# A change to a kernel

A Trainium2 kernel in raw Bass. Each change is traced through the code before it is run; then its result is given, and at the end why.

## The inputs

From the reference program:

~~~python
kernel_name = 'mk_sandwich_d2_jaxref_r8_c09c84'
~~~

The reference program's inputs, by name, type and shape:

~~~text
L0_attn_x: float32 [16, 512, 128]
L0_attn_w_qkv: float32 [3072, 128]
L0_attn_w_out: float32 [128, 1024]
L0_ffn_centroids: float32 [8, 128]
L0_ffn_ln_g: float32 [128]
L0_ffn_ln_b: float32 [128]
L0_ffn_w1: float32 [8, 128, 512]
L0_ffn_b1: float32 [8, 512]
L0_ffn_w2: float32 [8, 512, 128]
L0_ffn_b2: float32 [8, 128]
L1_attn_Wqkv: float32 [128, 384]
L1_attn_bqkv: float32 [384]
L1_attn_Wout: float32 [128, 128]
L1_attn_bout: float32 [128]
L1_ffn_W1: float32 [128, 512]
L1_ffn_b1: float32 [512]
L1_ffn_quantum_phases: float32 [512]
L1_ffn_quantum_weights_real: float32 [512]
L1_ffn_quantum_weights_imag: float32 [512]
L1_ffn_W2: float32 [512, 128]
L1_ffn_b2: float32 [128]
~~~

## The kernel

This version passes the check below. Parts that the changes do not touch are left out, as marked.

~~~python
from collections import namedtuple
from contextlib import ExitStack
import numpy as np
import concourse.bass as bass
from concourse import mybir
F32 = mybir.dt.float32
F32R = mybir.dt.float32r
BF16 = mybir.dt.bfloat16
I32 = mybir.dt.int32
ALU = mybir.AluOpType
ACT = mybir.ActivationFunctionType
AX_X = mybir.AxisListType.X
# ... lines 13 to 16 left out
def l0_attention(nc, x_in, w_l0, wo_l0, rope_l0, masks_q, masks_k, ident_in, x1, mean, comb1):
    NB, T, C = x_in.shape
# ... lines 19 to 29 left out
    SCALE = HD ** -0.5
    x_v = x_in.rearrange("b (t p) c -> b p t c", p=128)
    with ExitStack() as ctx:
        def sb(name, shape, dt=F32):
            return ctx.enter_context(nc.sbuf_tensor("a_" + name, shape, dt))
        def ps(name, shape):
            return ctx.enter_context(nc.psum_tensor("a_" + name, shape, F32))
        def sem(name):
            return ctx.enter_context(nc.semaphore("a_" + name))
# ... lines 39 to 44 left out
        ident = sb("ident", [128, 128])
# ... lines 46 to 71 left out
        comb = sb("comb", [128, NT])
# ... lines 73 to 83 left out
        loaded = sem("loaded")
# ... lines 85 to 166 left out
        def program(engine, step):
# ... lines 168 to 180 left out
        def _(sp):
            sp.dma_start(xpre[:], x_v[0]).then_inc(xpre_in, 16)
            sp.dma_start(ident[:], ident_in).then_inc(ident_loaded, 16)
            sp.dma_start(w_whole, w_l0).then_inc(w_loaded, 16)
            sp.dma_start(rope[:], rope_l0).then_inc(loaded, 16)
            sp.dma_start(mq[:], masks_q).then_inc(loaded, 16)
            sp.dma_start(mk[:], masks_k).then_inc(loaded, 16)
            sp.dma_start(wo_sb[:], wo_l0).then_inc(loaded, 16)
# ... lines 189 to 210 left out
        def _(pool):
# ... lines 212 to 215 left out
            def factors(b):
                pool.wait_ge(stats1, b + 1)
                nc.gpsimd.tensor_tensor(comb[:], ve[:], neg_half[:], ALU.pow).then_inc(comb_ready, 1)
            def sum_factors(b):
                pool.wait_ge(sum_stats, b + 1)
                nc.gpsimd.tensor_tensor(comb1[:, bass.ds(NT * b, NT)], ve3[:], neg_half[:], ALU.pow).then_inc(sum_step, 1)
# ... lines 222 to 226 left out
            pool.wait_ge(loaded, 16 * NLOADS)
# ... lines 228 to 248 left out
        def _(act):
            def turned(b, k, use, bank):
# ... lines 251 to 253 left out
                nc.scalar.copy(turn[:], proj[bank][:, 0:T]).then_inc(copied, 1)
                act.wait_ge(copied, use + 1)
                nc.scalar.copy(xnT_hi[k][:], turn[:]).then_inc(xnT_hi_ready, 1)
            def v_copy(k, n, use, bank):
                t, half = divmod(n, VH // HALF)
                act.wait_ge(proj_done, use + 1)
                nc.scalar.copy(v_sb[k][:, t, half * HALF:(half + 1) * HALF], proj[bank][:]).then_inc(copied, 1)
            act.wait_ge(ident_loaded, 16)
            nc.scalar.copy(identb[:], ident[:]).then_inc(identb_ready, 1)
            turned(0, 0, 0, 0)
            act.wait_ge(w_loaded, 16)
            nc.scalar.copy(w_hi[:], w_whole).then_inc(w_hi_ready, 1)
# ... lines 266 to 268 left out
            def projected(b, k, s, before, left):
# ... lines 270 to 272 left out
                for side, what in enumerate("qk"):
                    use, bank = use_of(b, k, s, what)
                    act.wait_ge(proj_done, use + 1)
                    nc.scalar.copy(raw[s % 2][:, side, :], proj[bank][:, 0:T]).then_inc(copied, 1)
            def rounded(n, s):
# ... lines 278 to 280 left out
                nc.scalar.copy(qB[s % 2][:], qT[s % 4][:]).then_inc(round_done, 1)
                act.wait_ge(add_done, 2 * n + 2)
                nc.scalar.copy(kB[s % 2][:, WIN:WIN + T], kT[s % 4][:]).then_inc(round_done, 1)
            def exponentials(m, sm):
                if sm % 2 == 0 and not (isinstance(m, int) and m < 4):
                    act.wait_ge(av_done, m - 2)
                for h in range(2):
# ... lines 288 to 290 left out
                    for c in range(2):
                        rows = slice(64 * c, 64 * c + 64)
                        nc.scalar.activation(dst[rows, :, 64 * c:64 * c + HB], src[rows], ACT.Exp,
                                             scale=SCALE).then_inc(exp_done, 1)
            def step(b, k, s, before, left):
# ... lines 296 to 302 left out
                if due(s, COPY_Y, before, left):
# ... lines 304 to 307 left out
                    nc.scalar.copy(ysb[:].rearrange("p t c -> p (t c)"), y_ps[:]).then_inc(y_copied, 1)
# ... lines 309 to 317 left out
        def _(dve):
# ... lines 319 to 330 left out
            def normalised(b):
                dve.wait_ge(comb_ready, b + 1)
                for t in range(NT):
                    ins = nc.vector.tensor_scalar(xpre[:, t, :], xpre[:, t, :], mv1[:, t, 0:1], comb[:, t:t + 1],
                                                  ALU.subtract, ALU.mult)
                ins.then_inc(xn_ready, 1)
            def turned_low(b, k):
                dve.wait_ge(xnT_hi_ready, b + 1)
                nc.vector.tensor_tensor(xnT_lo[k][:], turn[:], xnT_hi[k][:], ALU.subtract).then_inc(xnT_ready, 1)
# ... lines 340 to 343 left out
            nc.vector.tensor_tensor(w_lo[:], w_whole, w_hi[:], ALU.subtract).then_inc(w_ready, 1)
            dve.wait_ge(loaded, 16 * NLOADS)
# ... lines 346 to 357 left out
            def output(b):
                dve.wait_ge(rstd2_ready, b + 1)
                for t in range(NT):
                    ins = nc.vector.tensor_scalar(ysb[:, t, :], ysb[:, t, :], mv2[:, t, 0:1],
                                                  rstd2[:, t:t + 1], ALU.subtract, ALU.mult)
# ... lines 363 to 365 left out
                nc.vector.tensor_tensor(x1[:, bass.ds(NT * b, NT), :], ysb[:], xres[:], ALU.add).then_inc(x1_ready, 1)
            def sum_statistics(b):
# ... lines 368 to 371 left out
                for t in range(NT):
                    ins = nc.vector.bn_stats(st3[:, t, :], x1[:, NT * b + t, :])
# ... lines 374 to 380 left out
                nc.vector.tensor_scalar(mean[:, bass.ds(NT * b, NT)], mv3[:, :, 0], 1.0, None, ALU.mult)
# ... lines 382 to 433 left out
        def _(pe):
            def transposes(b, bank):
                pe.wait_ge(xn_ready, b + 1)
                for t in range(NT):
                    ins = nc.tensor.transpose(proj[bank][:, t * 128:(t + 1) * 128], xpre[:, t, :], ident[:])
                ins.then_inc(proj_done, 1)
            def value(k, n, bank, before_last=None):
                t, half = divmod(n, VH // HALF)
# ... lines 442 to 472 left out
            pe.wait_ge(loaded, 16 * NLOADS)
# ... lines 474 to 576 left out
                if maxima:
                    max_scores((s - LAG_MAX) % PAIRS)
                if s == TURN_X % PAIRS and formed(b, "xn", s):
                    transposes(b + 1, bank_of(b, k, s, "xn"))
                if shifted:
                    shifted_scores((s - LAG_EXP) % PAIRS)
                    shifts(n - LAG_EXP, (s - LAG_EXP) % PAIRS)
                if s % 2 == 1 and alive(LAG_SUM, before, left):
                    quad, chunk = quad_of(b, s, LAG_SUM)
                    pe.wait_ge(exp_done, 8 * quad + 8)
                    if before >= LAG_SUM + 2:
                        pe.wait_ge(norm_done, 2 * quad)
                    sums(chunk % 2)
                if s % 2 == 0 and alive(LAG_HEAD, before, left):
                    quad, chunk = quad_of(b, s, LAG_HEAD)
                    pe.wait_ge(rden_done, quad + 1)
                    if chunk == 0:
                        use, _ = use_of(b if s >= LAG_HEAD else b - 1, k if s >= LAG_HEAD else 1 - k, V_FIRST - 1, "v")
                        pe.wait_ge(copied, use + 1)
                    weighted_values(chunk, k if s >= LAG_HEAD else 1 - k, chunk % 2, 0)
            program(pe, step)
def routing(nc, x1, pos, pos_parts, placed, mean, comb, cent_t, ln_g, ln_b, ident_in, ones_in, before_in, spare_in, sorted_x):
    _, TILES, C = x1.shape
    E = cent_t.shape[1]
    CAP = TILES * 128 // E
    G4 = 4
    DIGITS = 8
    TIES = 3
    EARLY = E // 2
    with ExitStack() as ctx:
        def sb(name, shape, dt=F32):
            return ctx.enter_context(nc.sbuf_tensor("b_" + name, shape, dt))
        def ps(name, shape):
# ... lines 610 to 616 stand in the diff
        ones = sb("ones", [128, 128], BF16)
        before = sb("before", [128, 128], BF16)
        spare = sb("spare", [128, TILES])
        away = sb("away", [128, TILES])
        part = sb("part", [128, TILES])
        zz = [sb(f"zz{k}", [128, G4, C]) for k in range(2)]
        nT = [sb(f"nT{k}", [128, G4 * 128]) for k in range(2)]
        score = sb("score", [128, E, TILES])
        sign = sb("sign", [128, E, TILES], I32)
        key = sb("key", [128, E, TILES], I32)
        half_i = sb("half_i", [128, E, TILES], I32)
        half_j = sb("half_j", [128, E, TILES], I32)
        hi1 = sb("hi1", [128, E, TILES])
        lo1 = sb("lo1", [128, E, TILES])
        free = sb("free", [128, TILES])
        place = sb("place", [128, TILES])
        a1 = sb("a1", [128, TILES])
        b1 = sb("b1", [128, TILES])
        eq = sb("eq", [128, TILES])
        above = sb("above", [128, TILES])
        above2 = sb("above2", [128, TILES])
        tied = sb("tied", [128, TILES], BF16)
        taken = sb("taken", [128, TILES], BF16)
        run = sb("run", [128, TILES])
        rank = sb("rank", [128, TILES])
        junk = sb("junk", [128, TIES, TILES])
        junk3 = sb("junk3", [128, TIES])
        steps = sb("steps", [128, DIGITS, TIES])
        first = sb("first", [128, TIES])
        base = sb("base", [128, 1])
        thr = [sb(f"thr{k}", [128, 1]) for k in range(2)]
        tries = sb("tries", [128, TIES])
        tries_base = sb("tries_base", [128, TIES])
        count = sb("count", [128, TIES - 1], BF16)
        signs = sb("signs", [128, 1], BF16)
        junk_s = sb("junk_s", [128, TILES])
        minus_half = sb("minus_half", [128, 128], BF16)
        halves = sb("halves", [128, 1], BF16)
        digit = sb("digit", [128, 1])
        need = [sb(f"need{k}", [128, 1]) for k in range(3)]
        one_col = sb("one_col", [128, TILES])
        tp = [ps(f"tp{k}", [128, 512]) for k in range(2)]
        sp_ps = [ps(f"sp{k}", [128, 512]) for k in range(2)]
        tot = [ps(f"tot{k}", [128, 512]) for k in range(2)]
        pre_ps = ps("pre", [128, 512])
        all_ps = ps("all", [128, 512])
        loaded = sem("loaded")
        zz_ready = sem("zz_ready")
# ... lines 665 to 670 stand in the diff
        signs_ready = sem("signs_ready")
        set_ready = sem("set_ready")
        tot_ready = sem("tot_ready")
        tied_ready = sem("tied_ready")
        rank_ready = sem("rank_ready")
        early_ready = sem("early_ready")
        part_step = sem("part_step")
        NLOADS = 7
        CNT = 2 * DIGITS + 2
# ... lines 680 to 697 stand in the diff
            sp.dma_start(ones[:], ones_in).then_inc(loaded, 16)
            sp.dma_start(before[:], before_in).then_inc(loaded, 16)
            sp.dma_start(spare[:], spare_in).then_inc(loaded, 16)
        @block.gpsimd
        def _(pool):
            pool.wait_ge(early_ready, 1)
            for t in range(TILES):
                pool.indirect_dma_start(out=sorted_x,
                                        out_offset=bass.IndirectOffsetOnAxis(ap=pos_parts[0][:, t:t + 1], axis=0),
                                        in_=x1[:, t, :], in_offset=None).then_inc(placed[0], 16)
# ... lines 708 to 719 stand in the diff
                    nc.scalar.activation(junk_s[:], values, ACT.Sign, bias=tries[:, TIES - 1:TIES], scale=-1.0,
                                         accum_out=signs[:]).then_inc(signs_ready, 1)
                act.wait_ge(signs_ready, 2 * DIGITS * e + n + 1)
            with act.Fori(0, E - 1) as e:
                for d in range(DIGITS):
                    signed(a1[:], e, d, 1 + 3 * d if d else 2)
                for d in range(DIGITS):
                    signed(b1[:], e, DIGITS + d, 3 * (DIGITS + 1 + d) if d else 3 * DIGITS + 4)
# ... lines 728 to 753 stand in the diff
                nc.tensor.matmul(all_ps[:, 0:TILES], ones[:], flags[:], start=True, stop=True).then_inc(rank_ready, 1)
            with pe.Fori(0, E - 1) as e:
                for n in range(CNT):
                    tot_n = tot[n % 2]
                    if n % (DIGITS + 1) < DIGITS:
                        nc.tensor.matmul(tot_n[:, 2:3], ones[:], halves[:], start=True, stop=True,
                                         skip_group_check=True)
                        pe.wait_ge(cnt_ready, CNT * e + n + 1)
                        nc.tensor.matmul(tot_n[:, 0:2], ones[:], count[:], start=False, stop=True,
                                         skip_group_check=True)
                        pe.wait_ge(signs_ready, 2 * DIGITS * e + n - n // (DIGITS + 1) + 1)
                        nc.tensor.matmul(tot_n[:, 2:3], minus_half[:], signs[:], start=False, stop=True,
                                         skip_group_check=True).then_inc(tot_ready, 1)
                    else:
                        pe.wait_ge(cnt_ready, CNT * e + n + 1)
                        nc.tensor.matmul(tot_n[:, 0:2], ones[:], count[:], start=True, stop=True,
                                         skip_group_check=True).then_inc(tot_ready, 1)
                ranks(tied, 2 * e + 1)
                ranks(taken, 2 * e + 2)
            ranks(taken, 2 * (E - 1) + 1)
        @block.vector
        def _(dve):
            chained = [0]
            def link(ins):
# ... lines 778 to 783 stand in the diff
            nc.vector.memset(one_col[:], 1.0)
            nc.vector.memset(need[0][:], float(CAP))
            nc.vector.memset(count[:], 0.0)
            nc.vector.memset(halves[:], TILES / 2.0)
            for d in range(DIGITS):
                for k in range(TIES):
                    nc.vector.memset(steps[:, d, k:k + 1], (k + 1) * 4.0 ** d - (0.5 if k == TIES - 1 else 0.0))
            for k in range(TIES):
# ... lines 792 to 815 stand in the diff
            nc.vector.tensor_scalar(half_i[:], key[:], 16, 0xffff, ALU.arith_shift_right, ALU.bitwise_and)
            link(nc.vector.tensor_scalar(half_j[:], key[:], 0xffff, None, ALU.bitwise_and))
            nc.vector.tensor_scalar(hi1[:], half_i[:], 1.0, None, ALU.add)
            link(nc.vector.tensor_scalar(lo1[:], half_j[:], 1.0, None, ALU.add))
            assert chained[0] == DONE
            done = DONE
            def expert(e, last):
                step = [0]
                def link(ins):
                    step[0] += 1
                    ins.then_inc(chain, 1)
                    dve.wait_ge(chain, PER * e + done + step[0])
                totals = [0]
                def total(ins):
                    totals[0] += 1
                    ins.then_inc(cnt_ready, 1)
                    tot_n = tot[(totals[0] - 1) % 2]
                    return tot_n, lambda: dve.wait_ge(tot_ready, CNT * e + totals[0])
                def search(values, needed, thr):
                    nc.vector.memset(thr[:], 1.0)
                    link(nc.vector.tensor_copy(tries[:], first[:]))
                    for d in reversed(range(DIGITS)):
                        for k in range(TIES - 1):
                            ins = nc.vector.tensor_scalar(junk[:, k, :], values, tries[:, k:k + 1], None, ALU.is_ge,
                                                          ALU.add, accum_out=count[:, k:k + 1])
                        tot_n, wait_total = total(ins)
                        dve.wait_ge(chain, PER * e + done + step[0])
                        if d:
                            nc.vector.tensor_scalar(tries_base[:], steps[:, d - 1, :], thr[:], None, ALU.add)
                        wait_total()
                        link(nc.vector.tensor_scalar(junk3[:], tot_n[:, 0:TIES], needed[:], None, ALU.is_ge,
                                                     ALU.add, accum_out=digit[:]))
                        if d:
                            ins = nc.vector.scalar_tensor_tensor(tries[:], digit[:].to_broadcast([128, TIES]),
# ... lines 850 to 857 left out
                def ranked(flags_done, n):
# ... lines 859 to 861 left out
                    link(nc.vector.tensor_tensor(run[:], run[:], all_ps[:, 0:TILES], ALU.subtract))
# ... lines 863 to 866 left out
                else:
# ... lines 868 to 873 left out
                    link(nc.vector.tensor_tensor(need[1][:], need[0][:], tot_n[:, 0:1], ALU.subtract))
# ... lines 875 to 879 left out
                    nc.vector.tensor_tensor(need[2][:], need[1][:], tot_n[:, 0:1], ALU.subtract)
# ... lines 881 to 889 left out
                nc.vector.tensor_tensor(free[:], free[:], taken[:], ALU.subtract)
# ... lines 891 to 895 left out
            with dve.Fori(0, EARLY) as e:
                expert(e, False)
            dve.wait_ge(loaded, 16 * NLOADS)
# ... lines 899 to 901 left out
            with dve.Fori(EARLY, E - 1) as e:
                expert(e, False)
            expert(E - 1, True)
            nc.vector.tensor_copy(pos[:], place[:])
            part_link(3, nc.vector.tensor_tensor(away[:], place[:], spare[:], ALU.add))
            part_link(4, nc.vector.tensor_tensor(part[:], away[:], part[:], ALU.subtract))
            nc.vector.tensor_copy(pos_parts[1][:], part[:])
def expert_ffn(nc, x1, late_pos, placed, sorted_x, w1_d, b1_d, w2_d, b2_d, ln_g, ln_b, ident_in, sorted_out):
    _, TILES, C = x1.shape
    N = TILES * 128
    E, _, F = w1_d.shape
# ... lines 913 to 917 left out
    assert N // E == 2 * CH
# ... lines 919 to 922 left out
    with ExitStack() as ctx:
        def sb(name, shape, dt=F32):
            return ctx.enter_context(nc.sbuf_tensor("c_" + name + "_", shape, dt))
        def ps(name, shape):
            return ctx.enter_context(nc.psum_tensor("c_" + name + "_", shape, F32))
        def sem(name):
            return ctx.enter_context(nc.semaphore("c_" + name))
        gamma = sb("gamma", [128, 1])
        beta = sb("beta", [128, 1])
        ident = sb("ident", [128, 128])
# ... lines 933 to 942 left out
        zz = [sb(f"zz_{k}", [128, NT, C]) for k in range(2)]
# ... lines 944 to 958 left out
        loaded = sem("loaded")
# ... lines 960 to 978 left out
        def chunks(engine, one):
            for u in range(U):
                one(0, u, u == 0, False)
            with engine.Fori(1, TURNS - 1) as i:
                for u in range(U):
                    one(i, u, False, False)
            for u in range(U):
                one(TURNS - 1, u, False, True)
        block = ctx.enter_context(nc.Block())
        @block.sync
        def _(sp):
# ... lines 990 to 994 left out
            sp.dma_start(ident[:], ident_in).then_inc(loaded, 16)
            sp.wait_ge(placed[0], 16 * TILES)
            sp.dma_start(xs[0][:], x_v[0]).then_inc(xs_in[0], 16)
            sp.dma_start(gamma[:], ln_g).then_inc(loaded, 16)
            sp.dma_start(beta[:], ln_b).then_inc(loaded, 16)
# ... lines 1000 to 1023 left out
        def _(pool):
# ... lines 1025 to 1032 left out
            def late(first, many):
                for t in range(first, first + many):
                    pool.indirect_dma_start(out=sorted_x,
                                            out_offset=bass.IndirectOffsetOnAxis(ap=late_pos[:, t:t + 1], axis=0),
                                            in_=x1[:, t, :], in_offset=None).then_inc(placed[1], 16)
# ... lines 1038 to 1056 left out
        def _(act):
            def turn_in(c, k):
                act.wait_ge(turned, c + 1)
                nc.scalar.activation(hT[k % 2][:], in_ps[k % 2][:], ACT.Identity, bias=beta[:],
                                     scale=gamma[:]).then_inc(hT_ready, 1)
            act.wait_ge(loaded, 16 * 3)
            turn_in(0, 0)
            def second(c, u):
                act.wait_ge(y_done, c + 1)
                nc.scalar.activation(yT[:], y_ps[u % 2][:], ACT.Identity, bias=b2[u // 2][:]).then_inc(yT_ready, 1)
            def one(i, u, first, last):
                c = U * i + u
                w = u // 2
                if u % 2 == 0:
                    act.wait_ge(w_in[w], 64 * (i + 1))
                for f in range(NF):
                    act.wait_ge(h_done, NF * c + f + 1)
                    nc.scalar.activation(gT[u % 2][:, f, :], h_ps[f % 2][:], ACT.Gelu_apprx_tanh,
                                         bias=b1[w][:, f:f + 1]).then_inc(gelu_done, 1)
                    if f == 1 and not first:
                        second(c - 1, (u - 1) % U)
                    if f == 2 and not (last and u == U - 1):
                        turn_in(c + 1, u + 1)
            chunks(act, one)
            second(U * TURNS - 1, U - 1)
        @block.vector
        def _(dve):
# ... lines 1084 to 1100 left out
            def normalised(c, k):
                dve.wait_ge(factors_ready, c + 1)
                for t in range(NT):
                    last = nc.vector.tensor_scalar(zz[k % 2][:, t, :], xs[k][:, t, :], mv[k][:, t, 0:1],
                                                   factor[k][:, 1, t:t + 1], ALU.subtract, ALU.mult)
                last.then_inc(zz_ready, 1)
            def plain(c, k):
                dve.wait_ge(factors_ready, c + 1)
                for t in range(NT):
                    nc.vector.tensor_scalar(z[k][:, t, :], xs[k][:, t, :], mv[k][:, t, 0:1],
                                            factor[k][:, 0, t:t + 1], ALU.subtract, ALU.mult)
# ... lines 1112 to 1131 left out
            def output(c, u):
                dve.wait_ge(rstd2_ready, c + 1)
                for t in range(NT):
                    ins = nc.vector.tensor_scalar(resn[:, t, :], res[:, t, :], mv2[:, t, 0:1], rstd2[:, t:t + 1],
                                                  ALU.subtract, ALU.mult)
# ... lines 1137 to 1139 left out
            def one(i, u, first, last):
                c = U * i + u
                if not first:
                    output_statistics(c - 1, (u - 1) % U)
                if not (last and u >= U - 2):
                    statistics(c + 2, i + (u + 2) // U, (u + 2) % U)
                if not first:
                    output(c - 1, (u - 1) % U)
                if not (last and u >= U - 2):
                    dve.wait_ge(turned, c + 1)
                    normalised(c + 2, (u + 2) % U)
                if not (last and u == U - 1):
                    plain(c + 1, (u + 1) % U)
            chunks(dve, one)
# ... lines 1154 to 1156 left out
        def _(pe):
            def turn_in(c, k):
                pe.wait_ge(zz_ready, c + 1)
                for t in range(NT):
                    last = nc.tensor.transpose(in_ps[k % 2][:, t * 128:(t + 1) * 128], zz[k % 2][:, t, :], ident[:])
                last.then_inc(turned, 1)
            pe.wait_ge(loaded, 16 * 3)
# ... lines 1164 to 1170 left out
            def turn_back(c, u):
# ... lines 1172 to 1174 left out
                for t in range(NT):
                    ins = nc.tensor.transpose(back_ps[u % 2][:, t * 128:(t + 1) * 128],
                                              yT[:, t * 128:(t + 1) * 128], ident[:])
                ins.then_inc(back_done, 1)
            def one(i, u, first, last):
                c = U * i + u
                w = u // 2
                if u % 2 == 0:
                    pe.wait_ge(w_in[w], 64 * (i + 1))
                pe.wait_ge(hT_ready, c + 1)
                for f in range(NF):
                    if f >= 2 or not first:
                        pe.wait_ge(gelu_done, NF * c + f - 1)
                    nc.tensor.matmul(h_ps[f % 2][:], w1[w][:, f * 128:(f + 1) * 128], hT[u % 2][:],
                                     start=True, stop=True).then_inc(h_done, 1)
                    if f == 1 and not first:
                        second(c - 1, (u - 1) % U)
                    if f == 2 and not first:
                        turn_back(c - 1, (u - 1) % U)
                    if f == 2 and not (last and u == U - 1):
                        turn_in(c + 1, u + 1)
            chunks(pe, one)
            second(U * TURNS - 1, U - 1)
            turn_back(U * TURNS - 1, U - 1)
def l1_attention(nc, x, pos, sorted_rows, mean, rstd, wqk_d, wv_d, bqk_d, bv_d, wo_d, bo_d, rope_d, ident_in):
    _, TILES, C = x.shape
# ... lines 1201 to 1232 left out
    with ExitStack() as ctx:
        def sb(name, shape, dt=F32):
            return ctx.enter_context(nc.sbuf_tensor("d_" + name + "_", shape, dt))
        def ps(name, shape):
            return ctx.enter_context(nc.psum_tensor("d_" + name + "_", shape, F32))
        def sem(name):
            return ctx.enter_context(nc.semaphore("d_" + name))
# ... lines 1240 to 1247 left out
        ident = sb("ident", [128, 128])
        zz = sb("zz", [128, NT, C])
# ... lines 1250 to 1285 left out
        loaded = sem("loaded")
# ... lines 1287 to 1325 left out
        def turns(engine, step):
            for s in range(STAT_IN, 2 * STEPS):
                b, n = divmod(s, STEPS)
# ... lines 1329 to 1332 left out
            for s in range(STEPS * (NB - 2), STEPS * NB + LAST + 1):
                b, n = divmod(s, STEPS)
# ... lines 1335 to 1384 left out
        def _(sp):
            for dst, src in ((ident, ident_in), (wqk, wqk_d), (bqk, bqk_d), (rope, rope_d), (wv, wv_d),
                             (wo, wo_d), (bv, bv_d.to_broadcast([128, C])), (bo, bo_d.to_broadcast([128, C]))):
                sp.dma_start(dst[:], src).then_inc(loaded, 16)
# ... lines 1389 to 1419 left out
        def _(pool):
            def gather(group, tiles):
                for t in tiles:
                    pool.indirect_dma_start(out=x[:, t, :], out_offset=None, in_=sorted_rows,
                                            in_offset=bass.IndirectOffsetOnAxis(ap=pos[:, t:t + 1], axis=0)
# ... lines 1425 to 1452 left out
            def rests(e, side):
                pool.wait_ge(part1, 2 * e.n + side + 1)
                nc.gpsimd.tensor_tensor(rest[side][:], whole[side][:], part[side][:, 0, :],
                                        ALU.subtract).then_inc(rest_ready, 1)
            def third_parts(e, side):
                pool.wait_ge(part2, 2 * e.n + side + 1)
                nc.gpsimd.tensor_tensor(part[side][:, 2, :], rest[side][:], part[side][:, 1, :],
                                        ALU.subtract).then_inc(part3, 1)
            def step(turn, n):
# ... lines 1462 to 1497 left out
                if e is not None:
                    pool.wait_ge(yn_ready, 2 * e.n + 2)
                    rows = x[:, bass.ds(NT * e.n, NT), :]
                    nc.gpsimd.tensor_tensor(rows, yn[:], rows, ALU.add).then_inc(x_done, 1)
                e = of(turn, n, ROOT_SUM)
                if e is not None:
                    pool.wait_ge(var3_ready, e.n + 1)
                    nc.gpsimd.tensor_tensor(rstd[:, bass.ds(NT * e.n, NT)], ve3[:], neg_half[:],
# ... lines 1506 to 1509 left out
        def _(act):
            act.wait_ge(loaded, 16 * NLOADS)
            def exponentials(turn, n):
                g, r = divmod(n, UNITS)
                kt, pair = divmod(r, 2)
# ... lines 1515 to 1520 left out
            def read(what, e):
# ... lines 1522 to 1524 left out
                if what == "turn_in":
                    if not first:
                        act.wait_ge(t_formed, t_done_by("v", earlier(e)))
                    nc.scalar.copy(zT[:], bank[:]).then_inc(t_read, 1)
                if what[0] == "q":
# ... lines 1530 to 1532 left out
                    nc.scalar.activation(prod[:, c, :], bank[:], ACT.Identity, bias=bqk[:, c:c + 1]).then_inc(t_read, 1)
                if what == "v":
                    if not first:
                        act.wait_ge(v_ready, e.n)
                    nc.scalar.copy(v_raw[:].rearrange("p t c -> p (t c)"), bank[:]).then_inc(t_read, 1)
                if what == "att":
                    nc.scalar.copy(attT[:], bank[:]).then_inc(t_read, 1)
                if what == "y":
                    if not first:
                        act.wait_ge(yn_ready, 2 * e.n)
                    nc.scalar.copy(yb[:].rearrange("p t c -> p (t c)"), bank[:]).then_inc(t_read, 1)
            def step(turn, n):
# ... lines 1545 to 1550 left out
                for g in range(NG):
                    e = of(turn, n, UNITS * g + COPY_OUT)
                    if e is not None:
# ... lines 1554 to 1558 left out
                        nc.scalar.copy(oE[:], o_ps[:]).then_inc(oe_done, 1)
                for side in range(2):
                    e = of(turn, n, FIRST_PART[side])
                    if e is not None:
# ... lines 1563 to 1565 left out
                        nc.scalar.copy(part[side][:, 0, :], whole[side][:]).then_inc(part1, 1)
                    e = of(turn, n, SECOND_PART[side])
                    if e is not None:
                        act.wait_ge(rest_ready, 2 * e.n + side + 1)
                        nc.scalar.copy(part[side][:, 1, :], rest[side][:]).then_inc(part2, 1)
            turns(act, step)
        @block.vector
        def _(dve):
# ... lines 1574 to 1586 left out
            def normalised(e, half):
# ... lines 1588 to 1591 left out
                for t in range(2 * half, 2 * half + 2):
                    ins = nc.vector.tensor_scalar(zz[:, t, :], x[:, NT * e.n + t, :], mv1[e.k][:, t, 0:1],
                                                  rstd1[e.k][:, t:t + 1], ALU.subtract, ALU.mult)
                if half:
                    ins.then_inc(zz_ready, 1)
            def maximum(e, unit):
                g, r = divmod(unit, UNITS)
                pair, qt = divmod(r, NT)
# ... lines 1600 to 1619 left out
            def output(e, half):
# ... lines 1621 to 1624 left out
                for t in range(2 * half, 2 * half + 2):
                    ins = nc.vector.tensor_scalar(yn[:, t, :], yb[:, t, :], mv2[:, t, 0:1], rstd2[:, t:t + 1],
                                                  ALU.subtract, ALU.mult)
                ins.then_inc(yn_ready, 1)
            def own_steps(turn, n):
# ... lines 1630 to 1677 left out
                if e is not None:
# ... lines 1679 to 1681 left out
                    nc.vector.tensor_scalar(mean[:, bass.ds(NT * e.n, NT)], mv3[:, :, 0], 1.0, None, ALU.mult)
# ... lines 1683 to 1694 left out
            dve.wait_ge(loaded, 16 * NLOADS)
# ... lines 1696 to 1698 left out
        def _(pe):
# ... lines 1700 to 1707 left out
            def turn_in(e):
                pe.wait_ge(zz_ready, e.n + 1)
                for t in range(NT):
                    ins = nc.tensor.transpose(t_bank("turn_in", e)[:, t * 128:(t + 1) * 128], zz[:, t, :], ident[:])
# ... lines 1712 to 1721 left out
            def turn_out(e, g):
                pe.wait_ge(oe_done, NG * e.n + g + 1)
                for t in range(NT):
                    ins = nc.tensor.transpose(s_bank(f"out{g}", e)[:, 0, t * 128:(t + 1) * 128],
                                              oE[:, t * 128:(t + 1) * 128], ident[:])
                ins.then_inc(s_formed, 1)
            def turn_attention(e):
                pe.wait_ge(att_ready, e.n + 1)
                for t in range(NT):
                    ins = nc.tensor.transpose(t_bank("att", e)[:, t * 128:(t + 1) * 128], att[:, t, :], ident[:])
# ... lines 1732 to 1738 left out
            def scores(e, unit):
                g, r = divmod(unit, UNITS)
                pair, qt = divmod(r, NT)
                hp = 2 * g + pair
                if unit == 0:
                    pe.wait_ge(stacked[e.k], 16 * NSTACK * (e.half + 1))
                s_room(unit, e)
                for a in range(2):
                    rows = slice(64 * a, 64 * a + ROWS)
                    nc.tensor.matmul(s_bank(unit, e)[:, a, :], qs[e.k][rows, hp, qt * 128:(qt + 1) * 128],
                                     ks[e.k][rows, hp, :], start=True, stop=True).then_inc(s_formed, 1)
            def shifted(e, n):
                g, r = divmod(n, UNITS)
                kt, pair = divmod(r, 2)
# ... lines 1753 to 1775 left out
            def step(turn, n):
# ... lines 1777 to 1781 left out
                if e is not None:
                    scores(e, unit)
# ... lines 1784 to 1808 left out
            pe.wait_ge(loaded, 16 * NLOADS)
# ... lines 1810 to 1812 left out
def l1_ffn(nc, x, mean, rstd, w1_d, b1_d, phase_d, real_d, imag_d, w2_d, b2_d, ident_in, out):
    _, TILES, C = x.shape
# ... lines 1815 to 1817 left out
    F = w1_d.shape[1]
# ... lines 1819 to 1821 left out
    INV = 1.0 / (2 * np.pi)
# ... lines 1823 to 1826 left out
    TURN = 6.283185
    LAG_Y = 3
    out_v = out.rearrange("(n t p) c -> n p t c", p=128, t=NT)
    with ExitStack() as ctx:
        def sb(name, shape, dt=F32):
            return ctx.enter_context(nc.sbuf_tensor("e_" + name + "_", shape, dt))
        def ps(name, shape):
            return ctx.enter_context(nc.psum_tensor("e_" + name + "_", shape, F32))
        def sem(name):
            return ctx.enter_context(nc.semaphore("e_" + name))
# ... lines 1837 to 1844 left out
        ident = sb("ident", [128, 128])
# ... lines 1846 to 1856 left out
        zz = [sb(f"zz{k}", [128, NT, C]) for k in range(U)]
# ... lines 1858 to 1876 left out
        loaded = sem("loaded")
# ... lines 1878 to 1899 left out
        def chunks(engine, one):
            for c in range(2 * U):
                one(c, c // U, c % U, c, NCH - c)
            with engine.Fori(2, TURNS - 1) as i:
                for u in range(U):
                    one(U * i + u, i, u, NCH, NCH)
            for u in range(U):
                one(NCH - U + u, TURNS - 1, u, NCH, U - u)
        block = ctx.enter_context(nc.Block())
        @block.sync
        def _(sp):
            for dst, src in ((ident, ident_in), (w1, w1_d), (phase, phase_d), (b1, b1_d), (real, real_d), (imag, imag_d),
                             (b2, b2_d), (w2, w2_d.rearrange("(f p) c -> p f c", p=128))):
                sp.dma_start(dst[:], src).then_inc(loaded, 16)
            with sp.Fori(0, TURNS) as i:
# ... lines 1915 to 1921 left out
        def _(pool):
# ... lines 1923 to 1932 left out
            def sums(c, k, stores):
# ... lines 1934 to 1936 left out
                nc.gpsimd.tensor_tensor(xo[k][:], yn[k][:], x[:, bass.ds(NT * c, NT), :], ALU.add).then_inc(x_ready, 1)
            def one(c, turn, k, before, left):
                if before >= 1:
                    scaling(c - 1, 1 - k)
                if before >= 2:
                    sums(c - 2, k, turn - 1 if before >= 2 * U else None)
            chunks(pool, one)
# ... lines 1944 to 1947 left out
        def _(act):
            act.wait_ge(angles, 1)
            nc.scalar.activation(sine[:], theta[:], ACT.Sin, scale=TURN)
            nc.scalar.activation(cosine[:], quarter[:], ACT.Sin, scale=TURN).then_inc(sines, 1)
# ... lines 1952 to 1954 left out
            def rows(c, k):
# ... lines 1956 to 1958 left out
                for t in range(NT):
                    ins = nc.scalar.activation(yn[k][:, t, :], y_ps[k][:, t * C:(t + 1) * C], ACT.Identity,
                                               bias=shift2[k][:, t:t + 1], scale=rstd2[k][:, t:t + 1])
# ... lines 1962 to 1964 left out
            def angle(c, f):
                act.wait_ge(h_done, NF * c + f + 1)
                nc.scalar.activation(near[f][:], h_ps[f][:], ACT.Identity, bias=offset[:, f:f + 1],
                                     scale=0.1 * INV).then_inc(near_ready, 1)
            def sin(c, f):
                act.wait_ge(frac_ready, NF * c + f + 1)
                nc.scalar.activation(sn[f % 2][:], frac[f % 2][:], ACT.Sin, bias=offset_angle[:, f:f + 1],
                                     scale=TURN).then_inc(sin_ready, 1)
            def relu(c, k, f):
# ... lines 1974 to 1976 left out
                nc.scalar.activation(gT[k][:, f, :], pre[f % 2][:], ACT.Relu, bias=b1[:, f:f + 1]).then_inc(relu_done, 1)
            def one(c, turn, k, before, left):
                for f in range(NF):
                    angle(c, f)
                    if f >= 1:
                        sin(c, f - 1)
                    elif before >= 1:
                        sin(c - 1, NF - 1)
                    if f >= 2:
                        relu(c, k, f - 2)
                    elif before >= 1:
                        relu(c - 1, 1 - k, NF + f - 2)
                    if f == 1 and before >= 2:
                        rows(c - 2, k)
                    if f == 2 and left > 1:
                        turn_in(c + 1, 1 - k)
            chunks(act, one)
# ... lines 1994 to 1999 left out
        def _(dve):
# ... lines 2001 to 2005 left out
            def normalised(c, k):
                if not (isinstance(c, int) and c < U):
                    dve.wait_ge(turned, c - 1)
                for t in range(NT):
                    n = NT * c + t
                    ins = nc.vector.tensor_scalar(zz[k][:, t, :], x[:, n, :], mean[:, bass.ds(n, 1)],
                                                  rstd[:, bass.ds(n, 1)], ALU.subtract, ALU.mult)
# ... lines 2013 to 2015 left out
            dve.wait_ge(loaded, 16 * NLOADS)
            link(nc.vector.tensor_scalar(kk[:], phase[:], INV, MAGIC, ALU.mult, ALU.add))
            link(nc.vector.tensor_scalar(kk[:], kk[:], MAGIC, None, ALU.subtract))
# ... lines 2019 to 2022 left out
            link(nc.vector.tensor_scalar(kk[:], red[1][:], MAGIC, MAGIC, ALU.add, ALU.subtract))
            link(nc.vector.tensor_tensor(theta[:], red[1][:], kk[:], ALU.subtract))
            link(nc.vector.tensor_scalar(quarter[:], theta[:], 0.25, None, ALU.add))
            link(nc.vector.tensor_scalar(whole[:], quarter[:], MAGIC, MAGIC, ALU.add, ALU.subtract))
            nc.vector.tensor_tensor(quarter[:], quarter[:], whole[:], ALU.subtract).then_inc(angles, 1)
# ... lines 2028 to 2050 left out
            def fraction(c, f):
                dve.wait_ge(near_ready, NF * c + f + 1)
                nc.vector.scalar_tensor_tensor(frac[f % 2][:], h_ps[f][:], 0.1 * INV, near[f][:], ALU.mult,
                                               ALU.subtract).then_inc(frac_ready, 1)
# ... lines 2055 to 2060 left out
            def one(c, turn, k, before, left):
                for f in range(NF):
                    fraction(c, f)
                    if f >= 1:
                        combine(c, f - 1)
                    elif before >= 1:
                        combine(c - 1, NF - 1)
                    if f == 1 and left > U:
                        normalised(c + U, k)
                    if f == NF - 1 and before >= 1:
                        statistics(c - 1, 1 - k)
            chunks(dve, one)
# ... lines 2073 to 2075 left out
        def _(pe):
            def turn_in(c, k):
# ... lines 2078 to 2080 left out
                for t in range(NT):
                    ins = nc.tensor.transpose(in_ps[:, t * 128:(t + 1) * 128], zz[k][:, t, :], ident[:])
                ins.then_inc(turned, 1)
            pe.wait_ge(loaded, 16 * NLOADS)
# ... lines 2085 to 2104 left out
            def one(c, turn, k, before, left):
                for f in range(NF):
                    hidden(c, k, f)
                    if f >= LAG_Y:
                        second(c, k, f - LAG_Y)
                    elif before >= 1:
                        second(c - 1, 1 - k, NF + f - LAG_Y)
                    if f == 1 and left > 1:
                        turn_in(c + 1, 1 - k)
            chunks(pe, one)
            for f in range(NF - LAG_Y, NF):
                second(NCH - 1, 1, f)
def program(nc, a, out, B, T, C):
    TILES = B * T // 128
    sorted_x = nc.dram_tensor("sorted_x", (2 * B * T, C), F32).ap()
    sorted_x2 = nc.dram_tensor("sorted_x2", (B * T, C), F32).ap()
    with ExitStack() as ctx:
# ... lines 2122 to 2125 left out
        mean = ctx.enter_context(nc.sbuf_tensor("mean", [128, TILES], F32))
        comb = ctx.enter_context(nc.sbuf_tensor("comb", [128, TILES], F32))
        rstd = ctx.enter_context(nc.sbuf_tensor("rstd", [128, TILES], F32))
        l0_attention(nc, a["x"], a["l0_w"], a["l0_wo"], a["l0_rope"], a["l0_masks_q"], a["l0_masks_k"], a["ident"], x,
                     mean, comb)
        routing(nc, x, pos, pos_parts, placed, mean, comb, a["centroids"], a["ln_g"], a["ln_b"], a["ident"], a["ones"],
                a["before"], a["spare"], sorted_x)
        expert_ffn(nc, x, pos_parts[1], placed, sorted_x, a["e_w1"], a["e_b1"], a["e_w2"], a["e_b2"], a["ln_g"], a["ln_b"], a["ident"], sorted_x2)
        l1_attention(nc, x, pos, sorted_x2, mean, rstd, a["l1_wqk"], a["l1_wv"], a["l1_bqk"], a["l1_bv"], a["l1_wo"], a["l1_bo"],
                     a["l1_rope"], a["ident"])
        l1_ffn(nc, x, mean, rstd, a["f_w1"], a["f_b1"], a["f_phase"], a["f_real"], a["f_imag"], a["f_w2"], a["f_b2"],
               a["ident"], out)
# ... lines 2138 to 2155 left out
def l1_constants(T, heads, head_dim):
# ... lines 2157 to 2161 left out
    scale = head_dim ** -0.5
    return np.stack([cos2 * scale, sin2 * scale, cos2, sin2], axis=1).astype(np.float32)
# ... lines 2164 to 2176 left out
def kernel(L0_attn_x, L0_attn_w_qkv, L0_attn_w_out, L0_ffn_centroids, L0_ffn_ln_g, L0_ffn_ln_b, L0_ffn_w1, L0_ffn_b1,
# ... lines 2178 to 2191 left out
    B, T, C = x.shape
    bf = ml_dtypes.bfloat16
    give("x", x)
    give("ident", np.eye(128, dtype=np.float32))
# ... lines 2196 to 2204 left out
    E, _, F = np.asarray(L0_ffn_w1).shape
# ... lines 2206 to 2209 left out
    give("e_b1", np.asarray(L0_ffn_b1).reshape(E, F // 128, 128).transpose(0, 2, 1))
    give("e_w2", np.asarray(L0_ffn_w2))
    give("e_b2", np.asarray(L0_ffn_b2).reshape(E, C, 1))
# ... lines 2213 to 2230 left out
~~~

## The check

Each version is built for the chip and then run in the instruction-level simulator with its race detector on. The run must end, and the outputs must be finite and agree with the reference within bounds. A version can fail by a data race, a semaphore race, a deadlock, NaN or inf, wrong values, a read of memory that it has not written, or a refusal by the build. The simulator fills memory that was never written with NaN and refuses most reads of bytes that still belong to an earlier tile.

## Change 1, to the kernel above

~~~diff
--- before.py
+++ after.py
@@ -610,7 +610,8 @@
             return ctx.enter_context(nc.psum_tensor("b_" + name, shape, F32))
         def sem(name):
             return ctx.enter_context(nc.semaphore("b_" + name))
-        cent = sb("cent", [128, E])
+        cent = sb("cent", [128, 32])
+        scT = [sb(f"scT{k}", [128, 512]) for k in range(2)]
         gamma = sb("gamma", [128, 1])
         beta = sb("beta", [128, 1])
         ident = sb("ident", [128, 128])
@@ -665,6 +666,8 @@
         zz_turned = sem("zz_turned")
         nT_ready = sem("nT_ready")
         sc_done = sem("sc_done")
+        sc_out = sem("sc_out")
+        sc_turned = sem("sc_turned")
         sc_kept = sem("sc_kept")
         chain = sem("chain")
         cnt_ready = sem("cnt_ready")
@@ -680,18 +683,11 @@
         PER = 6 * DIGITS + 14
         DONE = 5
         GROUPS = TILES // G4
-        def groups(engine, one):
-            for m in range(4):
-                one(m, m % 2)
-            with engine.Fori(2, GROUPS // 2) as i:
-                for k in range(2):
-                    one(2 * i + k, k)
-        def at_least(m, n):
-            return not isinstance(m, int) or m >= n
+        QUARTETS = GROUPS // 4
         block = ctx.enter_context(nc.Block())
         @block.sync
         def _(sp):
-            sp.dma_start(cent[:], cent_t).then_inc(loaded, 16)
+            sp.dma_start(cent[:, 0:E], cent_t).then_inc(loaded, 16)
             sp.dma_start(gamma[:], ln_g).then_inc(loaded, 16)
             sp.dma_start(beta[:], ln_b).then_inc(loaded, 16)
             sp.dma_start(ident[:], ident_in).then_inc(loaded, 16)
@@ -708,12 +704,20 @@
         @block.scalar
         def _(act):
             act.wait_ge(loaded, 16 * NLOADS)
-            def one(m, k):
+            def scores_out(q):
+                act.wait_ge(sc_done, 4 * q + 4)
+                if q >= 2:
+                    act.wait_ge(sc_turned, q - 1)
+                nc.scalar.copy(scT[q % 2][:], sp_ps[q % 2][:]).then_inc(sc_out, 1)
+            for m in range(GROUPS):
                 act.wait_ge(zz_turned, m + 1)
-                if at_least(m, 2):
+                if m >= 2:
                     act.wait_ge(sc_done, m - 1)
-                nc.scalar.activation(nT[k][:], tp[k][:], ACT.Identity, bias=beta[:], scale=gamma[:]).then_inc(nT_ready, 1)
-            groups(act, one)
+                nc.scalar.activation(nT[m % 2][:], tp[m % 2][:], ACT.Identity, bias=beta[:],
+                                     scale=gamma[:]).then_inc(nT_ready, 1)
+                if m % 4 == 0 and m >= 4:
+                    scores_out(m // 4 - 1)
+            scores_out(QUARTETS - 1)
             def signed(values, e, n, link):
                 act.wait_ge(chain, PER * e + DONE + link)
                 with nc.allow_low_precision(reason="whole numbers up to 64"):
@@ -728,26 +732,36 @@
         @block.tensor
         def _(pe):
             pe.wait_ge(loaded, 16 * NLOADS)
-            def scores(m, k):
+            pe.wait_ge(set_ready, 1)
+            def scores(m):
+                q, g = divmod(m, 4)
                 pe.wait_ge(nT_ready, m + 1)
-                if at_least(m, 2):
-                    pe.wait_ge(sc_kept, m - 1)
-                for t in range(G4):
-                    ins = nc.tensor.matmul(sp_ps[k][:, t * E:(t + 1) * E], nT[k][:, t * 128:(t + 1) * 128], cent[:],
-                                           start=True, stop=True)
-                ins.then_inc(sc_done, 1)
-            def one(m, k):
+                if g == 0 and q >= 2:
+                    pe.wait_ge(sc_out, q - 1)
+                nc.tensor.matmul(sp_ps[q % 2][32 * g:32 * (g + 1), :], cent[:], nT[m % 2][:], start=True,
+                                 stop=True, tile_position=(0, 32 * g)).then_inc(sc_done, 1)
+            def scores_turned(q):
+                pe.wait_ge(sc_out, q + 1)
+                if q >= 2:
+                    pe.wait_ge(sc_kept, q - 1)
+                for u in range(G4):
+                    ins = nc.tensor.transpose(tot[q % 2][:, u * 128:(u + 1) * 128], scT[q % 2][:, u * 128:(u + 1) * 128],
+                                              ident[:])
+                ins.then_inc(sc_turned, 1)
+            for m in range(GROUPS):
                 pe.wait_ge(zz_ready, m + 1)
-                if at_least(m, 2):
+                if m >= 2:
                     pe.wait_ge(nT_ready, m - 1)
                 for t in range(G4):
-                    ins = nc.tensor.transpose(tp[k][:, t * 128:(t + 1) * 128], zz[k][:, t, :], ident[:])
+                    ins = nc.tensor.transpose(tp[m % 2][:, t * 128:(t + 1) * 128], zz[m % 2][:, t, :], ident[:])
                 ins.then_inc(zz_turned, 1)
-                if at_least(m, 1):
-                    scores(m - 1, 1 - k)
-            groups(pe, one)
-            scores(GROUPS - 1, 1)
-            pe.wait_ge(set_ready, 1)
+                if m >= 1:
+                    scores(m - 1)
+                if m % 4 == 1 and m >= 5:
+                    scores_turned(m // 4 - 1)
+            scores(GROUPS - 1)
+            scores_turned(QUARTETS - 1)
+            pe.wait_ge(sc_kept, QUARTETS)
             def ranks(flags, n):
                 pe.wait_ge(tied_ready, n)
                 nc.tensor.matmul(pre_ps[:, 0:TILES], before[:], flags[:], start=True, stop=True)
@@ -778,6 +792,7 @@
                 chained[0] += 1
                 ins.then_inc(chain, 1)
                 dve.wait_ge(chain, chained[0])
+            nc.vector.memset(cent[:, E:32], 0.0)
             link(nc.vector.memset(base[:], 0.0))
             nc.vector.memset(free[:], 1.0)
             nc.vector.memset(place[:], 0.0)
@@ -792,24 +807,23 @@
                 nc.vector.memset(first[:, k:k + 1],
                                  (k + 1) * 4.0 ** (DIGITS - 1) + (0.5 if k == TIES - 1 else 1.0))
             nc.vector.memset(minus_half[:], -0.5).then_inc(set_ready, 1)
-            def kept(m, k):
-                dve.wait_ge(sc_done, m + 1)
-                nc.vector.tensor_copy(score[:, :, bass.ds(m * G4, G4)],
-                                      sp_ps[k][:, 0:G4 * E].rearrange("p (t e) -> p e t", e=E)).then_inc(sc_kept, 1)
-            def one(m, k):
-                if at_least(m, 2):
+            def kept(q):
+                dve.wait_ge(sc_turned, q + 1)
+                nc.vector.tensor_copy(score[:, :, 16 * q:16 * (q + 1)].rearrange("p e (g u) -> p e g u", g=4),
+                                      tot[q % 2][:].rearrange("p (u g e) -> p e g u", u=G4, e=32)[:, 0:E, :, :]
+                                      ).then_inc(sc_kept, 1)
+            for m in range(GROUPS):
+                if m >= 2:
                     dve.wait_ge(zz_turned, m - 1)
                 for u in range(G4):
                     t = m * G4 + u
-                    ins = nc.vector.tensor_scalar(zz[k][:, u, :], x1[:, t, :], mean[:, bass.ds(t, 1)],
-                                                  comb[:, bass.ds(t, 1)], ALU.subtract, ALU.mult)
+                    ins = nc.vector.tensor_scalar(zz[m % 2][:, u, :], x1[:, t, :], mean[:, t:t + 1],
+                                                  comb[:, t:t + 1], ALU.subtract, ALU.mult)
                 ins.then_inc(zz_ready, 1)
-                if at_least(m, 2):
-                    kept(m - 2, k)
-            groups(dve, one)
-            for m in range(GROUPS - 2, GROUPS):
-                kept(m, m % 2)
-            dve.wait_ge(sc_kept, GROUPS)
+                if m % 4 == 3 and m >= 7:
+                    kept(m // 4 - 1)
+            kept(QUARTETS - 1)
+            dve.wait_ge(sc_kept, QUARTETS)
             bits = score[:].bitcast(I32)
             link(nc.vector.tensor_scalar(sign[:], bits, 31, -2 ** 31, ALU.arith_shift_right, ALU.bitwise_or))
             link(nc.vector.tensor_tensor(key[:], bits, sign[:], ALU.bitwise_xor))
~~~

### Trace

**Step 1. Hunks in order.**
- Allocation: `cent` grows from [128, E] to [128, 32]. `scT` adds two [128, 512] fp32 buffers. No new PSUM.
- Semaphores: `sc_out` and `sc_turned` are new.
- `groups` and `at_least` go and `QUARTETS` comes in. The load goes to `cent[:, 0:E]`.
- ACT: static loop over m. `scores_out(q)` copies `sp_ps[q % 2]` to `scT[q % 2]`.
- PE: the `set_ready` wait moves to the front. `scores` writes a 32-partition strip of `sp_ps[q % 2]`. `scores_turned` transposes `scT` into `tot[q % 2]`. A `sc_kept` wait precedes the expert phase.
- DVE: `memset(cent[:, E:32])` is added. `kept(q)` reads `tot` and writes 16 tiles of `score`. The loop is static.

**Step 2. Sizes.** `TILES / 2.0` with "whole numbers up to 64" points to TILES = 64, so GROUPS = 16 and QUARTETS = 4. `N // E == 2 * CH` with a 512-token chunk would give N = 8192 and E = 8. CH itself is left out. The old `G4 * E` fitted beside 512 columns, and `cent` at 32 columns holds E = 8. SBUF grows by 4096 + 96 bytes per partition. The routing buffers are mostly 256 to 2048 bytes each, so the growth is small. The PSUM banks remain tp 2, sp 2, tot 2, pre and all, which makes 8.

**Step 3. Who writes `cent` before PE reads it?** Columns 0:8 come from the DMA, counted in `loaded` (seven loads: cent, gamma, beta, ident, ones, before, spare; NLOADS = 7). Columns 8:32 come from the DVE memset. PE waits for both `loaded` and `set_ready`. `set_ready` is on `memset(minus_half)`, which is issued after the cent memset on the strict-FIFO DVE. In addition, `link(nc.vector.memset(base...))` stands between with a wait on `chain`. The DMA and the memset name disjoint bytes, so no order between them is needed for the named accesses. The Trainium skill does mention read-modify-write for DMA pieces under 512 B, but does not say that neighbouring bytes are rewritten with stale data. The memset is not linked, so `chained[0] == DONE` keeps its count of 5.

**Step 4. Can the front wait on `set_ready` block?** DVE reaches the `minus_half` memset with only its own `chain` waits before it among the printed lines. Nothing there needs PE.

**Step 5. The column-tiled matmul.** `cent[:]` is [K=128, M=32], `nT[m % 2][:]` is [128, 512], and the output is `sp_ps[q % 2][32 * g:32 * (g + 1), :]`: 32 partitions by 512 fp32, exactly one 2 KiB bank. The starts are 0, 32, 64 and 96, matching `tile_position=(0, 32 * g)` as the column tile rule asks. Row tile 0 covers all of K. Does `start=True` for g = 1 spoil g = 0? It clears bits per bank × quadrant written, and clears no data. Each group is a single matmul, so nothing accumulates. All four share one row tile, so the row-tile collision rule is not touched.

**Step 6. Is the whole bank written before ACT copies it?** `scores_out(q)` waits `sc_done >= 4q + 4`. For q = 0 that is 4, after m = 0..3 filled the four quadrants. Rows 8..31 of each strip are zeros times finite values, so no NaN enters the transpose. PE matmuls complete in order, so the count names the right four.

**Step 7. Reuse of `nT`, `tp` and `zz`.** At ACT m = 2, `sc_done >= 1` means scores(0) has read nT[0]; at m = 15, 14 covers scores(13). At PE m = 2, `nT_ready >= 1` means ACT has read tp[0]. At DVE m = 2, `zz_turned >= 1` frees zz[0]. All the counts hold, since `sc_done` still rises once per m.

**Step 8. Reuse of `sp_ps`.** scores(8) has q = 2, g = 0 and waits `sc_out >= 1`, the copy of quartet 0. scores(12) waits for 2. While ACT reads bank q % 2, PE writes only quartet q + 1 in the other bank. No collision follows.

**Step 9. Reuse of `scT` and `tot`.** scores_out(2) waits `sc_turned >= 1` and scores_out(3) waits for 2; both cover the transposes two quartets back. scores_turned(2) waits `sc_kept >= 1`, which is kept(0) done with tot[0]; scores_turned(3) waits for 2. DVE reads only the tot bank that PE is not writing.

**Step 10. Deadlock by walking.** At ACT m = 4, the activation gives nT_ready 5, then `sc_done >= 4` is awaited. PE m = 4 transposes, then runs scores(3), which needs nT_ready 4: met. At PE m = 5, transposes need zz_ready 6 and nT_ready 4. scores(4) needs 5, which precedes ACT's wait. scores_turned(0) needs sc_out 1, given by ACT at m = 4. DVE m = 7 needs zz_turned 6, then kept(0) needs sc_turned 1. PE m = 5 needs only zz_ready 6, already given.
Middle: PE m = 13 runs scores_turned(2) and needs sc_out 3 from ACT m = 12, plus sc_kept 1 from DVE m = 7. DVE m = 15 runs kept(2), which needs that turn.
Tail: PE scores(15) gives sc_done 16, ACT scores_out(3) gives sc_out 4, and PE scores_turned(3) needs sc_kept 2 from DVE m = 11. kept(3) gives sc_kept 4, releasing both PE and DVE. Loop calls cover q = 0, 1, 2 on every engine and the tail covers q = 3. No cycle appears.

**Step 11. Indices.** The strip puts expert e of group 4q + g at row 32g + e, token column 128u + p. Transpose u places it at tot[p, 128u + 32g + e]. `"p (u g e) -> p e g u"` with u = 4, e = 32 gives g = 4, and `[:, 0:E]` drops the padding. The destination is 16q + 4g + u, and the tile of group m = 4q + g is 4m + u, the same number. For q = 3, g = 3, u = 3 both are 63. All of `score` is written before the `bits` read, guarded by `sc_kept >= QUARTETS`.

**Step 12. Legality of `kept`.** The source is PSUM fp32 with partition plus three free dims (steps 1, 32, 128), within the 4-D layout. The destination is SBUF with matching shape [128, 8, 4, 4]. One PSUM input only. The ACT copy and the fp32 transposes are ordinary forms; each transpose fills 128 columns of one bank.

**Step 13. Hand-over of `tot` to the experts.** The expert matmuls begin with `halves` into tot[0], column 2:3, without waiting for `cnt_ready`. The removed per-group waits might have left this open, but `pe.wait_ge(sc_kept, QUARTETS)` precedes it. The transposes leave bits set. The `start=True` matmul with 128 output rows clears the bank in all quadrants before the `start=False` ones. `tot[1]` gets the same at n = 1.

**Step 14. Numerics.** The fp32 product has its operands swapped, so summation order could differ in the last bits, and a near tie in the capacity ranking could move a token. Rounding type is unchanged, and the identity transpose only moves values. This is a small residual risk.

**Step 15. Weighing.** No certain fault was found. The riskiest new access is the early `halves` write into `tot` after its new use as transpose bank, closed by `pe.wait_ge(sc_kept, QUARTETS)`. What remains is a builder objection to the column-tiled fp32 matmul or a ranking flip. The forecast is a pass.

Verdict before the run: it passes the check (chance of passing: 83 in 100).

### Result

The version passed the check. It also gave the right result on a Trainium2 chip.

## Why change 1 passed

A near version failed with a data race:

~~~text
PsumBankConflict: PSUM bank conflict (core 0): PE WRITE(b_tot0) and the earlier DVE READ(b_tot0) both use PSUM bank 4, partitions 0-31, and nothing orders them: the earlier instruction is DVE instruction #1544 and engine PE is only synchronized with DVE instructions through #1543.
Prior Instruction I-22445 : DVE TensorCopy wait:S[b_sc_turned]>=3 out=[dt.float32@b_score_set+32:[[512, 128], [64, 8], [1, 16]]] in=[dt.float32@b_tot0_set:[[512, 128], [1, 8], [32, 4], [128, 4]]]  update:S[b_sc_kept]++1
[cut]
~~~

From that version to this one:

~~~diff
--- before.py
+++ after.py
@@ -762,4 +762,5 @@
             scores(GROUPS - 1)
             scores_turned(QUARTETS - 1)
+            pe.wait_ge(sc_kept, QUARTETS)
             def ranks(flags, n):
                 pe.wait_ge(tied_ready, n)
~~~

The easiest place to break was the hand-over of `tot` from the new score transposes to the expert totals. The first expert matmul writes `tot_n[:, 2:3]` from `halves` before its `cnt_ready` wait, so that wait orders nothing for it. The line that keeps it right is `pe.wait_ge(sc_kept, QUARTETS)`: it holds PE until all four `kept` copies are complete.

The near version lacks exactly this line. Its message names a DVE read of `b_tot0` that waits `b_sc_turned>=3` and writes `b_score_set+32`: this is `kept(2)`, where 16 · 2 = 32. PE's last DVE waits there are `zz_ready >= 16` at m = 15 and `sc_kept >= 2` in `scores_turned(3)`. DVE issues `kept(2)` directly after the m = 15 normalisation, which fits "synchronized through #1543" against #1544. The PE instruction is not named. It is likely the `halves` matmul, because `scores_turned(3)` writes `tot[1]`.

The deciding rule is in the PSUM skill page and the message: a TensorE write and a VectorE read of one bank and quadrant need an order. The code shows the missing wait. The page says the hardware does not arbitrate such a collision. The near version on a chip: not run.

The trace in hindsight. The forecast was right. Step 13 decided it: it noticed that `halves` goes into `tot[0]` "without waiting for `cnt_ready`" and closed this with `sc_kept >= 4`. Steps 8 and 9 support it with recounted thresholds: `sc_out` 1 and 2, `sc_turned` 1 and 2, `sc_kept` 1 and 2.

Step 2 inferred TILES = 64 and E = 8 with CH left out; the message's `[64, 8]` pattern confirms both.

The result settles step 14's doubt about a ranking flip for the tested inputs, and step 15's about a builder objection to the column-tiled fp32 matmul. Step 3's doubt about a small DMA beside the memset did not show in either run.

To carry over. When a change gives PSUM banks a new producer and reader before an existing phase, find that phase's first write to each bank and check that a wait covers the last new read, especially where that write is issued ahead of the phase's own wait.
